# A change to a kernel

A Trainium2 kernel in raw Bass. Each change is traced through the code before it is run; then its result is given, and at the end why.

## The inputs

From the reference program:

~~~python
kernel_name = 'mk_dlrm_tower_d1_rec_r8_7f3dee'
~~~

The reference program's inputs, by name, type and shape:

~~~text
r_dense_features: float32 [2048, 128]
ids: int32 [2048, 26]
tbl_0: float32 [125000, 128]
tbl_1: float32 [1000, 128]
tbl_2: float32 [12500, 128]
tbl_3: float32 [1000, 128]
tbl_4: float32 [1000, 128]
tbl_5: float32 [1250, 128]
tbl_6: float32 [12500, 128]
tbl_7: float32 [1250, 128]
tbl_8: float32 [12500, 128]
tbl_9: float32 [1000, 128]
tbl_10: float32 [12500, 128]
tbl_11: float32 [1000, 128]
tbl_12: float32 [1250, 128]
tbl_13: float32 [1250, 128]
tbl_14: float32 [12500, 128]
tbl_15: float32 [1250, 128]
tbl_16: float32 [1250, 128]
tbl_17: float32 [1000, 128]
tbl_18: float32 [1000, 128]
tbl_19: float32 [1250, 128]
tbl_20: float32 [1250, 128]
tbl_21: float32 [12500, 128]
tbl_22: float32 [12500, 128]
tbl_23: float32 [1250, 128]
tbl_24: float32 [1250, 128]
tbl_25: float32 [12500, 128]
W_top1: float32 [607, 512]
b_top1: float32 [512]
W_top2: float32 [512, 256]
b_top2: float32 [256]
W_top3: float32 [256, 1]
~~~

## The kernel

This version passes the check below.

~~~python
import concourse.bass as bass
from concourse import mybir
from contextlib import ExitStack
P = 128
TABLES = 26
F = TABLES + 1
HALF = F // 2
QUAD = 32
QUADS = P // QUAD
GROUP = 4
LOOKED_UP = 11
GATHERED = TABLES - LOOKED_UP
GROUPS = -(-GATHERED // GROUP)
LOOK_GROUPS = -(-LOOKED_UP // 2)
COLS = 4
COL_LOADS = -(-LOOKED_UP // COLS)
LOOK_FIRST = 3
SLOTS = 2
FLIP_BANKS = 3
MARK_SLOTS = 4
FEAT_PITCH = 28
F_PER_CHUNK = 9
CHUNKS = F // F_PER_CHUNK
CHUNK = F_PER_CHUNK * HALF
G_EXT = F + HALF
BANK = 512
def pair_index(i, j):
    return i * F - i * (i + 1) // 2 + (j - i - 1)
def feature_order(table_rows):
    by_size = sorted(range(TABLES), key=lambda t: table_rows[t])
    small = by_size[LOOKED_UP - 1::-1]
    return [t for t in range(TABLES) if t not in small] + small
def row_chunk(rows):
    return max(r for r in range(1, P + 1) if rows % r == 0)
def tower(nc, dense_columns, ids_by_sample, ids_in_pairs, row_numbers, tables, small_rows, eye, w1_pairs, w1, b1,
          w2, b2, w3, out):
    fp32, fp32r, i32 = mybir.dt.float32, mybir.dt.float32r, mybir.dt.int32
    ALU = mybir.AluOpType
    ACT = mybir.ActivationFunctionType
    batch, H1, H2 = dense_columns.shape[1], w1.shape[1], w2.shape[1]
    tiles = batch // P
    pairs = tiles // 2
    H1C, H2C = H1 // P, H2 // P
    PAIRS = F * (F - 1) // 2
    order = feature_order([t.shape[0] for t in tables])
    small = [tables[t] for t in order[GATHERED:]]
    R = [row_chunk(t.shape[0]) for t in small]
    N_CHUNKS = [t.shape[0] // r for t, r in zip(small, R)]
    MAX_CHUNKS = max(N_CHUNKS)
    FIRST_CHUNK = [sum(N_CHUNKS[:s]) for s in range(LOOKED_UP)]
    HALF_CHUNKS = -(-MAX_CHUNKS // 2)
    assert H1C == 4 and H2C == 2 and GROUPS == 4
    ctx = ExitStack()
    with ctx:
        def sb(name, shape, dt=fp32):
            return ctx.enter_context(nc.sbuf_tensor(name, shape, dt))
        def pb(name, shape):
            return ctx.enter_context(nc.psum_tensor(name, shape, fp32))
        def sem(name):
            return ctx.enter_context(nc.semaphore(name))
        idx = sb("idx", [P, tiles, TABLES], i32)
        dense_sb = sb("dense_sb", [P, 2, 2 * P])
        emb = sb("emb", [P, SLOTS, GATHERED * P])
        hi = [sb(f"hi_{s}", [P, N_CHUNKS[s], P], fp32r) for s in range(LOOKED_UP)]
        lo = [sb(f"lo_{s}", [P, N_CHUNKS[s], P], fp32r) for s in range(LOOKED_UP)]
        row_no = sb("row_no", [P, LOOKED_UP, MAX_CHUNKS])
        id_cols = sb("id_cols", [P, LOOKED_UP, 2 * P], i32)
        marks = sb("marks", [P, MARK_SLOTS, HALF_CHUNKS, 2 * P], fp32r)
        ident = sb("ident", [P, P])
        feats = sb("feats", [P, 2, P, FEAT_PITCH])
        dots = sb("dots", [P, G_EXT * QUAD])
        pair_dots = sb("pair_dots", [P, 2, F, HALF])
        xT = sb("xT", [P, CHUNKS, 2, P])
        w1p_sb = sb("w1p_sb", [P, CHUNKS, H1])
        w1d_sb = sb("w1d_sb", [P, H1])
        w2_sb = sb("w2_sb", [P, H1C, H2])
        w3_sb = sb("w3_sb", [P, H2C])
        b1_sb = sb("b1_sb", [P, H1C])
        b2_sb = sb("b2_sb", [P, H2C])
        hT = sb("hT", [P, H1C + H2C, 2 * P])
        y_sb = sb("y_sb", [1, 2, 2 * P])
        h1T, h2T = hT[:, 0:H1C, :], hT[:, H1C:H1C + H2C, :]
        IN_FEATS = 5
        whole = feats[:, :, :, :].rearrange("d u p f -> d (u p f)")
        places = [whole[:, MAX_CHUNKS * P * s:MAX_CHUNKS * P * (s + 1)].rearrange("p (c d) -> p c d", d=P)
                  for s in range(IN_FEATS)]
        places += [dots[:, :].rearrange("p (c d) -> p c d", d=P),
                   hT[:, :, :].rearrange("p c (u d) -> p (c u) d", d=P),
                   w1p_sb[:, :, :].rearrange("p c (u d) -> p (c u) d", d=P),
                   w2_sb[:, :, :].rearrange("p c (u d) -> p (c u) d", d=P)]
        PLACES = len(places)
        w1b_sb = xT[:, :, :, :].rearrange("p c u s -> p (c u s)")[:, 0:H1]
        def place(s):
            return s if s < PLACES else s - PLACES + IN_FEATS
        def waiting(s):
            return places[place(s)][:, 0:N_CHUNKS[s], :]
        flip_ps = pb("flip_ps", [P, FLIP_BANKS, GROUP, P])
        gram_ps = pb("gram_ps", [P, QUAD, QUAD])
        pairs_ps = pb("pairs_ps", [P, CHUNKS, P])
        mlp_ps = pb("mlp_ps", [P, 2, BANK])
        s_idx = [sem("first_idx_loaded"), sem("idx_loaded")]
        s_ident = sem("ident_loaded")
        s_weights = sem("weights_loaded")
        s_raw = [sem(f"raw_table_loaded_{v}") for v in range(PLACES)]
        s_rows = sem("row_numbers_loaded")
        s_cols = [sem(f"id_columns_loaded_{g}") for g in range(COL_LOADS)]
        s_emb = [[sem(f"gathered_{v}_{k}") for k in range(GROUPS)] for v in range(SLOTS)]
        s_dense = [sem(f"dense_loaded_{b}") for b in range(2)]
        s_dense_kept = sem("pairs_dense_kept")
        s_zeroed = sem("gram_psum_zeroed")
        s_hi = sem("tables_hi")
        s_lo = sem("tables_lo")
        s_marked = sem("half_tables_marked")
        s_looked = sem("half_tables_looked_up")
        s_flip = sem("groups_flipped")
        s_kept = [sem("even_tiles_groups_kept"), sem("odd_tiles_groups_kept")]
        s_found = sem("looked_up_groups_kept")
        s_gram = sem("tiles_grammed")
        s_blocks = sem("dots_transposed")
        s_unroll = sem("tiles_unrolled")
        s_pairs = sem("tiles_paired")
        s_xT = sem("tiles_in_xT")
        s_w1d = sem("w1_dense_summed")
        s_mm = sem("mlp_products")
        s_act = sem("mlp_activations")
        s_out = [sem(f"out_stored_{b}") for b in range(2)]
        block = ctx.enter_context(nc.Block())
        def features_in(k):
            return range(1 + GROUP * k, 1 + min(GROUP * (k + 1), GATHERED))
        def looked_in(k):
            return range(2 * k, min(2 * k + 2, LOOKED_UP))
        PER_PAIR = LOOK_GROUPS + 2 * GROUPS
        def turn_look(i, k):
            return k if i == 0 and k < LOOK_FIRST else GROUPS + PER_PAIR * i + k
        def turn_flip(t, k):
            if t == 0:
                return LOOK_FIRST + k
            i, even = (t - 1) // 2, (t - 1) % 2
            return GROUPS + PER_PAIR * i + LOOK_GROUPS + GROUPS * even + k
        emptied_by = {turn_look(i, k): (s_found, LOOK_GROUPS * i + k + 1)
                      for i in range(pairs) for k in range(LOOK_GROUPS)}
        emptied_by |= {turn_flip(t, k): (s_kept[t % 2], GROUPS * (t // 2) + k + 1)
                       for t in range(tiles) for k in range(GROUPS)}
        STEPS = H1C + H2C + 1
        def pace(t, n):
            if t == 0:
                return None
            i = (t - 2) // 2
            if t == 1:
                return s_looked, n + 2
            if t % 2 == 0:
                return s_looked, 2 * LOOKED_UP * i + n * 2 * LOOKED_UP // GATHERED
            flips = [(s_flip, GROUPS * (2 * i + 1) + k + 1) for k in range(GROUPS)]
            parts = [(s_mm, STEPS * (i - 1) + q + 1) for q in range(1, STEPS)] if i else []
            next_flips = [(s_flip, GROUPS * (2 * i + 2) + k + 1) for k in range(GROUPS)]
            places = flips + parts + next_flips
            return places[n * len(places) // GATHERED]
        @block.sync
        def _(sp):
            def load_columns(i, g):
                a, b = COLS * g, min(COLS * (g + 1), LOOKED_UP)
                sp.dma_start(id_cols[:, a:b, :], ids_in_pairs[i:i + 1, a:b, :].broadcast_to(
                    [P, b - a, 2 * P])).then_inc(s_cols[g], 16)
            def load_table(s):
                sp.dma_start(waiting(s), small_rows[:, FIRST_CHUNK[s]:FIRST_CHUNK[s] + N_CHUNKS[s], :]
                             ).then_inc(s_raw[place(s)], 16)
            def load_dense(i):
                sp.dma_start(dense_sb[:, i % 2, :], dense_columns[:, 2 * P * i:2 * P * (i + 1)]
                             ).then_inc(s_dense[i % 2], 16)
            def store(i):
                sp.wait_ge(s_act, STEPS * (i + 1))
                sp.dma_start(out[2 * P * i:2 * P * (i + 1), :].rearrange("p o -> o p"),
                             y_sb[:, i % 2, :]).then_inc(s_out[i % 2], 16)
            sp.dma_start(idx[:, 0, :], ids_by_sample[:, 0, :]).then_inc(s_idx[0], 16)
            load_table(0)
            load_columns(0, 0)
            sp.dma_start(row_no[:, :, :], row_numbers).then_inc(s_rows, 16)
            load_table(1)
            sp.dma_start(idx[:, 1:tiles, :], ids_by_sample[:, 1:tiles, :]).then_inc(s_idx[1], 16)
            sp.dma_start(ident[:, :], eye).then_inc(s_ident, 16)
            for s in range(2, LOOKED_UP):
                if s % COLS == 0:
                    load_columns(0, s // COLS)
                if s >= PLACES:
                    sp.wait_ge(s_lo, place(s) + 1)
                load_table(s)
            load_dense(0)
            load_dense(1)
            sp.dma_start(w1d_sb[:, :], w1[0:P, :]).then_inc(s_weights, 16)
            sp.dma_start(w1b_sb, w1[P + PAIRS:2 * P + PAIRS, :]).then_inc(s_weights, 16)
            sp.dma_start(w3_sb[:, :], w3).then_inc(s_weights, 16)
            sp.dma_start(b1_sb[:, :], b1).then_inc(s_weights, 16)
            sp.dma_start(b2_sb[:, :], b2).then_inc(s_weights, 16)
            sp.wait_ge(s_lo, LOOKED_UP)
            sp.dma_start(w2_sb[:, :, :], w2.rearrange("(c p) n -> p c n", p=P)).then_inc(s_weights, 16)
            sp.dma_start(w1p_sb[0:CHUNK, :, :], w1_pairs).then_inc(s_weights, 16)
            for i in range(1, pairs):
                for g in range(COL_LOADS):
                    sp.wait_ge(s_marked, 2 * LOOKED_UP * (i - 1) + 2 * min(COLS * (g + 1), LOOKED_UP))
                    load_columns(i, g)
                if i >= 2:
                    sp.wait_ge(s_mm, STEPS * (i - 2) + H1C)
                    load_dense(i)
                    store(i - 2)
            store(pairs - 2)
            store(pairs - 1)
            for b in range(2):
                sp.wait_ge(s_out[b], 16 * pairs // 2)
        @block.gpsimd
        def _(pool):
            for t in range(tiles):
                v = t % SLOTS
                if t < 2:
                    pool.wait_ge(s_idx[t], 16)
                for k in range(GROUPS):
                    if t >= SLOTS:
                        pool.wait_ge(s_flip, GROUPS * (t - SLOTS) + k + 1)
                    for f in features_in(k):
                        if pace(t, f - 1):
                            pool.wait_ge(*pace(t, f - 1))
                        nc.gpsimd.indirect_dma_start(
                            emb[:, v, (f - 1) * P:f * P], None, tables[order[f - 1]][:, :],
                            bass.IndirectOffsetOnAxis(ap=idx[:, t, order[f - 1]:order[f - 1] + 1], axis=0),
                        ).then_inc(s_emb[v][k], 16)
        @block.tensor
        def _(pe):
            def await_bank(m):
                if m >= FLIP_BANKS:
                    pe.wait_ge(*emptied_by[m - FLIP_BANKS])
            def flip(t, k):
                v, m = t % SLOTS, turn_flip(t, k)
                await_bank(m)
                pe.wait_ge(s_emb[v][k], 16 * len(features_in(k)) * (t // SLOTS + 1))
                for f in features_in(k):
                    last = nc.tensor.transpose(flip_ps[:, m % FLIP_BANKS, (f - 1) % GROUP, :], emb[:, v, (f - 1) * P:f * P],
                                               ident[:, :])
                last.then_inc(s_flip, 1)
            def look_up(i, k):
                m = turn_look(i, k)
                await_bank(m)
                for s in looked_in(k):
                    half = N_CHUNKS[s] // 2
                    if i == 0:
                        pe.wait_ge(s_lo, s + 1)
                    for x in range(2):
                        h = 2 * s + x
                        pe.wait_ge(s_marked, 2 * LOOKED_UP * i + h + 1)
                        for c in range(half):
                            for part in (hi, lo):
                                last = nc.tensor.matmul(
                                    flip_ps[:, m % FLIP_BANKS, 2 * (s % 2):2 * (s % 2) + 2, :],
                                    part[s][0:R[s], half * x + c, :],
                                    marks[0:R[s], h % MARK_SLOTS, c, :],
                                    start=(x == 0 and c == 0 and part is hi),
                                    stop=(x == 1 and c == half - 1 and part is lo))
                        last.then_inc(s_looked, 1)
            def gram(t, part):
                u = t % 2
                if part == 0:
                    pe.wait_ge(s_kept[u], GROUPS * (t // 2 + 1))
                    pe.wait_ge(s_found, LOOK_GROUPS * (t // 2 + 1))
                    pe.wait_ge(s_dense_kept, t // 2 + 1)
                    if t:
                        pe.wait_ge(s_blocks, 2 * t)
                for n in range(QUAD // 4 * part, QUAD // 4 * (part + 1)):
                    for j in range(QUADS):
                        row = feats[:, u, QUAD * j + n, 0:F]
                        last = nc.tensor.matmul(gram_ps[QUAD * j:QUAD * j + F, n, 0:F], row, row,
                                                start=True, stop=True)
                if part == 3:
                    last.then_inc(s_gram, 1)
            def pair_rows(t):
                pe.wait_ge(s_unroll, t + 1)
                if t:
                    pe.wait_ge(s_xT, t)
                rows = pair_dots[:, t % 2, :, :].rearrange("p f k -> p (f k)")
                for c in range(CHUNKS):
                    last = nc.tensor.transpose(pairs_ps[0:CHUNK, c, :], rows[:, CHUNK * c:CHUNK * (c + 1)],
                                               ident[:, :])
                last.then_inc(s_pairs, 1)
            def layer(i, q):
                bank = mlp_ps[:, q % 2, 0:2 * P]
                if q != 1 and (i or q):
                    pe.wait_ge(s_act, STEPS * i + max(q - 1, 0))
                if q < H1C:
                    for c in range(CHUNKS):
                        nc.tensor.matmul(bank, w1p_sb[0:CHUNK, c, q * P:(q + 1) * P],
                                         xT[0:CHUNK, c, :, :], start=(c == 0), stop=False)
                    last = nc.tensor.matmul(bank, w1d_sb[:, q * P:(q + 1) * P],
                                            dense_sb[:, i % 2, :], start=False, stop=True)
                else:
                    for c in range(H1C):
                        if q == H1C:
                            pe.wait_ge(s_act, STEPS * i + c + 1)
                        last = nc.tensor.matmul(bank, w2_sb[:, c, (q - H1C) * P:(q - H1C + 1) * P],
                                                h1T[:, c, :], start=(c == 0), stop=(c == H1C - 1))
                last.then_inc(s_mm, 1)
            def first_layer(i, chunks=range(H1C)):
                for q in chunks:
                    if q == 0:
                        pe.wait_ge(s_xT, 2 * i + 2)
                    layer(i, q)
            def second_layer(i):
                for q in range(H2C):
                    layer(i, H1C + q)
            def third_layer(i):
                for c in range(H2C):
                    pe.wait_ge(s_act, STEPS * i + H1C + c + 1)
                    last = nc.tensor.matmul(mlp_ps[0:1, 0, 0:2 * P], w3_sb[:, c:c + 1], h2T[:, c, :],
                                            start=(c == 0), stop=(c == H2C - 1))
                last.then_inc(s_mm, 1)
            def looking_up(i, groups=range(LOOK_GROUPS)):
                for k in groups:
                    look_up(i, k)
                    if i and k == 1:
                        pair_rows(2 * i - 1)
            def weave(t):
                for part in range(4):
                    gram(t, part)
                    flip(t + 1, part)
            def layers(i):
                first_layer(i - 1, range(1, 3))
                pair_rows(2 * i)
                first_layer(i - 1, range(3, H1C))
                second_layer(i - 1)
                third_layer(i - 1)
            pe.wait_ge(s_ident, 16)
            pe.wait_ge(s_zeroed, 1)
            looking_up(0, range(LOOK_FIRST))
            for k in range(GROUPS):
                flip(0, k)
            looking_up(0, range(LOOK_FIRST, LOOK_GROUPS))
            weave(0)
            pair_rows(0)
            weave(1)
            pe.wait_ge(s_weights, 16 * 7)
            pe.wait_ge(s_w1d, 1)
            last = pairs - 1
            for i in range(1, pairs):
                looking_up(i)
                first_layer(i - 1, range(0, 1))
                weave(2 * i)
                if i < last:
                    layers(i)
                    weave(2 * i + 1)
            first_layer(last - 1, range(1, 2))
            gram(tiles - 1, 0)
            first_layer(last - 1, range(2, 3))
            gram(tiles - 1, 1)
            pair_rows(tiles - 2)
            gram(tiles - 1, 2)
            gram(tiles - 1, 3)
            first_layer(last - 1, range(3, H1C))
            second_layer(last - 1)
            pair_rows(tiles - 1)
            third_layer(last - 1)
            first_layer(last)
            second_layer(last)
            third_layer(last)
        def keep_flipped(engine, copy, t, k):
            u, m, n = t % 2, turn_flip(t, k), len(features_in(k))
            engine.wait_ge(s_flip, GROUPS * t + k + 1)
            copy(feats[:, u, :, 1 + GROUP * k:1 + GROUP * k + n],
                 flip_ps[:, m % FLIP_BANKS, 0:n, :].rearrange("d f p -> d p f")).then_inc(s_kept[u], 1)
        @block.vector
        def _(dve):
            def lay_out(t):
                dve.wait_ge(s_gram, t + 1)
                if t:
                    dve.wait_ge(s_unroll, t)
                for g0, n in ((0, F), (F, HALF)):
                    nc.vector.transpose(
                        dots[:, g0 * QUAD:(g0 + n) * QUAD].rearrange("p (g f) -> p g f", f=QUAD),
                        gram_ps[:, :, 0:n].rearrange("p n g -> p g n")).then_inc(s_blocks, 1)
                dve.wait_ge(s_blocks, 2 * (t + 1))
                if t >= 2:
                    dve.wait_ge(s_pairs, t - 1)
                src = bass.AP(tensor=dots, offset=QUAD, ap=[[G_EXT * QUAD, P], [QUAD + 1, F], [QUAD, HALF]])
                nc.vector.tensor_copy(pair_dots[:, t % 2, :, :], src).then_inc(s_unroll, 1)
            def mark(i, h):
                s, x = h // 2, h % 2
                half = N_CHUNKS[s] // 2
                if h % (2 * COLS) == 0:
                    dve.wait_ge(s_cols[s // COLS], 16 * (i + 1))
                g = 2 * LOOKED_UP * i + h
                if g >= MARK_SLOTS:
                    dve.wait_ge(s_looked, g - MARK_SLOTS + 1)
                for c in range(half):
                    last = nc.vector.tensor_scalar(
                        marks[0:R[s], h % MARK_SLOTS, c, :], id_cols[0:R[s], s, :],
                        row_no[0:R[s], s, half * x + c:half * x + c + 1], None, ALU.is_equal)
                last.then_inc(s_marked, 1)
            def split_lo(s):
                dve.wait_ge(s_hi, s + 1)
                nc.vector.tensor_tensor(lo[s][0:R[s], :, :], waiting(s)[0:R[s], :, :], hi[s][0:R[s], :, :].bitcast(fp32),
                                        ALU.subtract).then_inc(s_lo, 1)
            def mark_table(i, s):
                if i == 0:
                    split_lo(s)
                mark(i, 2 * s)
                mark(i, 2 * s + 1)
            nc.vector.memset(gram_ps[:, :, :], 0.0).then_inc(s_zeroed, 1)
            dve.wait_ge(s_rows, 16)
            mark_table(0, 0)
            mark_table(0, 1)
            for i in range(pairs):
                if i:
                    lay_out(2 * i - 1)
                for s in range(2, LOOKED_UP):
                    mark_table(i, s)
                if i == 0:
                    dve.wait_ge(s_weights, 16 * 7)
                    nc.vector.tensor_tensor(w1d_sb[:, :], w1d_sb[:, :], w1b_sb, ALU.add).then_inc(s_w1d, 1)
                lay_out(2 * i)
                if i + 1 < pairs:
                    mark_table(i + 1, 0)
                    mark_table(i + 1, 1)
            lay_out(tiles - 1)
        @block.scalar
        def _(act):
            def keep(t, k):
                keep_flipped(act, nc.scalar.copy, t, k)
            def keep_looked(i, k):
                m, f, n = turn_look(i, k), 1 + GATHERED + 2 * k, len(looked_in(k))
                act.wait_ge(s_looked, 2 * (LOOKED_UP * i + looked_in(k)[-1] + 1))
                nc.scalar.copy(feats[:, :, :, f:f + n].rearrange("d u p f -> d f u p"),
                               flip_ps[:, m % FLIP_BANKS, 0:2 * n, :].rearrange("d (f u) p -> d f u p", u=2)
                               ).then_inc(s_found, 1)
            def keep_dense(i):
                act.wait_ge(s_dense[i % 2], 16 * (i // 2 + 1))
                if i:
                    act.wait_ge(s_gram, 2 * i)
                nc.scalar.copy(feats[:, :, :, 0], dense_sb[:, i % 2, :].rearrange(
                    "d (u p) -> d u p", u=2)).then_inc(s_dense_kept, 1)
            def keep_pairs(t):
                if t >= 2:
                    act.wait_ge(s_mm, STEPS * (t // 2 - 1) + H1C)
                act.wait_ge(s_pairs, t + 1)
                nc.scalar.copy(xT[0:CHUNK, :, t % 2, :], pairs_ps[0:CHUNK, :, :]).then_inc(s_xT, 1)
            def activate(i, chunks):
                for q in chunks:
                    act.wait_ge(s_mm, STEPS * i + q + 1)
                    h, b, c = (h1T, b1_sb, q) if q < H1C else (h2T, b2_sb, q - H1C)
                    nc.scalar.activation(h[:, c, :], mlp_ps[:, q % 2, 0:2 * P], ACT.Relu,
                                         bias=b[:, c:c + 1]).then_inc(s_act, 1)
            def keep_y(i):
                act.wait_ge(s_mm, STEPS * (i + 1))
                if i >= 2:
                    act.wait_ge(s_out[i % 2], 16 * (i // 2))
                nc.scalar.copy(y_sb[:, i % 2, :], mlp_ps[0:1, 0, 0:2 * P]).then_inc(s_act, 1)
            SECOND_LAYER = range(H1C, H1C + H2C)
            for s in range(LOOKED_UP):
                act.wait_ge(s_raw[place(s)], 16 * (1 if s < PLACES else 2))
                nc.scalar.copy(hi[s][0:R[s], :, :], waiting(s)[0:R[s], :, :]).then_inc(s_hi, 1)
                if s == IN_FEATS + 1:
                    act.wait_ge(s_lo, IN_FEATS)
                    keep_looked(0, 0)
                if s == IN_FEATS + 3:
                    keep_looked(0, 1)
            keep_looked(0, 2)
            keep_dense(0)
            for k in range(GROUPS):
                keep(0, k)
            for k in range(LOOK_FIRST, LOOK_GROUPS):
                keep_looked(0, k)
            for i in range(pairs):
                if i:
                    keep_looked(i, 0)
                    keep_dense(i)
                    keep_looked(i, 1)
                    keep_pairs(2 * i - 1)
                    for k in range(2, LOOK_GROUPS):
                        keep_looked(i, k)
                    if i == 1:
                        act.wait_ge(s_weights, 16 * 7)
                    activate(i - 1, range(0, 1))
                for k in range(GROUPS):
                    keep(2 * i + 1, k)
                if i:
                    activate(i - 1, range(1, 3))
                keep_pairs(2 * i)
                if i:
                    activate(i - 1, range(3, H1C))
                    activate(i - 1, SECOND_LAYER)
                if i < pairs - 1:
                    if i:
                        keep_y(i - 1)
                    for k in range(GROUPS):
                        keep(2 * i + 2, k)
            keep_pairs(tiles - 1)
            keep_y(pairs - 2)
            activate(pairs - 1, range(H1C))
            activate(pairs - 1, SECOND_LAYER)
            keep_y(pairs - 1)
def kernel(**inputs):
    import numpy as np
    import concourse.bacc as bacc
    from concourse.bass_utils import run_bass_kernel_spmd
    nc = bacc.Bacc("TRN2", target_bir_lowering=False, num_devices=1)
    arrays = {}
    def dram(name, a):
        a = np.ascontiguousarray(a)
        arrays[name] = a
        return nc.dram_tensor(name, a.shape, mybir.dt.from_np(a.dtype), kind="ExternalInput").ap()
    dense = np.asarray(inputs["r_dense_features"])
    ids_a = np.asarray(inputs["ids"])
    tables = [dram(f"tbl_{f}", inputs[f"tbl_{f}"]) for f in range(TABLES)]
    order = feature_order([t.shape[0] for t in tables])
    small = order[GATHERED:]
    tiles = dense.shape[0] // P
    ids_by_sample = dram("ids_by_sample", ids_a.reshape(tiles, P, TABLES).transpose(1, 0, 2))
    ids_in_pairs = ids_a[:, small].reshape(tiles // 2, 2 * P, LOOKED_UP).transpose(0, 2, 1)
    n_chunks = np.array([tables[t].shape[0] // row_chunk(tables[t].shape[0]) for t in small])
    chunk = np.arange(n_chunks.max())
    row_numbers = (np.arange(P)[:, None, None] * n_chunks[:, None] + chunk).astype(np.float32)
    w1 = np.asarray(inputs["W_top1"])
    place = [0] + [t + 1 for t in order]
    rows = np.empty((F_PER_CHUNK, HALF, CHUNKS), np.int64)
    for f in range(F):
        for k in range(1, HALF + 1):
            i, j = sorted((place[f], place[(f + k) % F]))
            rows[f % F_PER_CHUNK, k - 1, f // F_PER_CHUNK] = P + pair_index(i, j)
    w1_pairs = w1[rows.reshape(CHUNK, CHUNKS)]
    small_rows = np.zeros((P, n_chunks.sum(), P), np.float32)
    for s, t in enumerate(small):
        rows_of = np.asarray(inputs[f"tbl_{t}"]).reshape(-1, n_chunks[s], P)
        small_rows[0:len(rows_of), n_chunks[:s].sum():n_chunks[:s + 1].sum(), :] = rows_of
    def columns(a):
        return np.asarray(a).reshape(-1, P).T
    out = nc.dram_tensor("out_y", (dense.shape[0], 1), mybir.dt.float32, kind="ExternalOutput").ap()
    tower(nc, dram("dense_columns", dense.T), ids_by_sample, dram("ids_in_pairs", ids_in_pairs), dram("row_numbers", row_numbers), tables,
          dram("small_rows", small_rows), dram("eye", np.eye(P, dtype=np.float32)), dram("w1_pairs", w1_pairs),
          dram("w1", w1), dram("b1", columns(inputs["b_top1"])), dram("w2", inputs["W_top2"]),
          dram("b2", columns(inputs["b_top2"])), dram("w3", columns(inputs["W_top3"])), out)
    r = run_bass_kernel_spmd(nc, [arrays], core_ids=[0])
    return r.results[0]["out_y"]
~~~

## The check

Each version is built for the chip and then run in the instruction-level simulator with its race detector on. The run must end, and the outputs must be finite and agree with the reference within bounds. A version can fail by a data race, a semaphore race, a deadlock, NaN or inf, wrong values, a read of memory that it has not written, or a refusal by the build. The simulator fills memory that was never written with NaN and refuses most reads of bytes that still belong to an earlier tile. The race detector takes semaphore waits and drains, with what follows from them, as order. Queue order serves between TensorE's matmuls and transposes, except in the row-tile case below; on another engine it does not order a compute instruction's write after an earlier compute instruction's read, whatever the distance. It also counts as data races, when nothing orders them, two engines on one PSUM bank and 32-partition quadrant, reads included; two matmuls from different row tiles of one tiling mode into one bank and quadrant; and two Pool instructions in which different Q7 cores both read or both write the same 16 partitions, the cores being counted from each operand's start partition. A wait on an engine's compute instruction covers its earlier compute instructions. Most reads of SBUF or PSUM bytes last written under another tensor's name are refused, padding included.

## Change 1, to the kernel above

~~~diff
--- before.py
+++ after.py
@@ -103,6 +103,7 @@
         s_weights = sem("weights_loaded")
         s_raw = [sem(f"raw_table_loaded_{v}") for v in range(PLACES)]
         s_rows = sem("row_numbers_loaded")
+        s_numbers = sem("id_columns_made_fp32")
         s_cols = [sem(f"id_columns_loaded_{g}") for g in range(COL_LOADS)]
         s_emb = [[sem(f"gathered_{v}_{k}") for k in range(GROUPS)] for v in range(SLOTS)]
         s_dense = [sem(f"dense_loaded_{b}") for b in range(2)]
@@ -127,40 +128,45 @@
         block = ctx.enter_context(nc.Block())
         def features_in(k):
             return range(1 + GROUP * k, 1 + min(GROUP * (k + 1), GATHERED))
+        def columns_in(g):
+            return slice(COLS * g, min(COLS * (g + 1), LOOKED_UP))
         def looked_in(k):
             return range(2 * k, min(2 * k + 2, LOOKED_UP))
-        PER_PAIR = LOOK_GROUPS + 2 * GROUPS
+        turns = []
+        for i in range(pairs):
+            early = LOOK_FIRST
+            turns += [("look", i, k) for k in range(early)]
+            turns += [("flip", 2 * i, k) for k in range(GROUPS)] if i < 2 else []
+            turns += [("look", i, k) for k in range(early, LOOK_GROUPS)]
+            turns += [("flip", 2 * i + 1, k) for k in range(GROUPS)]
+            turns += [("flip", 2 * i + 2, k) for k in range(GROUPS)] if 1 <= i < pairs - 1 else []
+        turn_of = {what: m for m, what in enumerate(turns)}
         def turn_look(i, k):
-            return k if i == 0 and k < LOOK_FIRST else GROUPS + PER_PAIR * i + k
+            return turn_of["look", i, k]
         def turn_flip(t, k):
-            if t == 0:
-                return LOOK_FIRST + k
-            i, even = (t - 1) // 2, (t - 1) % 2
-            return GROUPS + PER_PAIR * i + LOOK_GROUPS + GROUPS * even + k
+            return turn_of["flip", t, k]
         emptied_by = {turn_look(i, k): (s_found, LOOK_GROUPS * i + k + 1)
                       for i in range(pairs) for k in range(LOOK_GROUPS)}
         emptied_by |= {turn_flip(t, k): (s_kept[t % 2], GROUPS * (t // 2) + k + 1)
                        for t in range(tiles) for k in range(GROUPS)}
         STEPS = H1C + H2C + 1
         def pace(t, n):
-            if t == 0:
+            i = (t - 2) // 2
+            if t < 4:
                 return None
-            i = (t - 2) // 2
-            if t == 1:
-                return s_looked, n + 2
             if t % 2 == 0:
                 return s_looked, 2 * LOOKED_UP * i + n * 2 * LOOKED_UP // GATHERED
             flips = [(s_flip, GROUPS * (2 * i + 1) + k + 1) for k in range(GROUPS)]
-            parts = [(s_mm, STEPS * (i - 1) + q + 1) for q in range(1, STEPS)] if i else []
+            parts = [(s_mm, STEPS * (i - 1) + q + 1) for q in range(1, STEPS)]
             next_flips = [(s_flip, GROUPS * (2 * i + 2) + k + 1) for k in range(GROUPS)]
             places = flips + parts + next_flips
             return places[n * len(places) // GATHERED]
         @block.sync
         def _(sp):
             def load_columns(i, g):
-                a, b = COLS * g, min(COLS * (g + 1), LOOKED_UP)
-                sp.dma_start(id_cols[:, a:b, :], ids_in_pairs[i:i + 1, a:b, :].broadcast_to(
-                    [P, b - a, 2 * P])).then_inc(s_cols[g], 16)
+                of = columns_in(g)
+                sp.dma_start(id_cols[:, of, :], ids_in_pairs[i:i + 1, of, :].broadcast_to(
+                    [P, of.stop - of.start, 2 * P])).then_inc(s_cols[g], 16)
             def load_table(s):
                 sp.dma_start(waiting(s), small_rows[:, FIRST_CHUNK[s]:FIRST_CHUNK[s] + N_CHUNKS[s], :]
                              ).then_inc(s_raw[place(s)], 16)
@@ -172,8 +178,8 @@
                 sp.dma_start(out[2 * P * i:2 * P * (i + 1), :].rearrange("p o -> o p"),
                              y_sb[:, i % 2, :]).then_inc(s_out[i % 2], 16)
             sp.dma_start(idx[:, 0, :], ids_by_sample[:, 0, :]).then_inc(s_idx[0], 16)
+            load_columns(0, 0)
             load_table(0)
-            load_columns(0, 0)
             sp.dma_start(row_no[:, :, :], row_numbers).then_inc(s_rows, 16)
             load_table(1)
             sp.dma_start(idx[:, 1:tiles, :], ids_by_sample[:, 1:tiles, :]).then_inc(s_idx[1], 16)
@@ -196,7 +202,7 @@
             sp.dma_start(w1p_sb[0:CHUNK, :, :], w1_pairs).then_inc(s_weights, 16)
             for i in range(1, pairs):
                 for g in range(COL_LOADS):
-                    sp.wait_ge(s_marked, 2 * LOOKED_UP * (i - 1) + 2 * min(COLS * (g + 1), LOOKED_UP))
+                    sp.wait_ge(s_marked, 2 * LOOKED_UP * (i - 1) + 2 * columns_in(g).stop)
                     load_columns(i, g)
                 if i >= 2:
                     sp.wait_ge(s_mm, STEPS * (i - 2) + H1C)
@@ -300,8 +306,8 @@
                     if q == 0:
                         pe.wait_ge(s_xT, 2 * i + 2)
                     layer(i, q)
-            def second_layer(i):
-                for q in range(H2C):
+            def second_layer(i, chunks=range(H2C)):
+                for q in chunks:
                     layer(i, H1C + q)
             def third_layer(i):
                 for c in range(H2C):
@@ -314,43 +320,50 @@
                     look_up(i, k)
                     if i and k == 1:
                         pair_rows(2 * i - 1)
-            def weave(t):
-                for part in range(4):
+            def weave(t, parts):
+                for part in parts:
                     gram(t, part)
                     flip(t + 1, part)
-            def layers(i):
-                first_layer(i - 1, range(1, 3))
-                pair_rows(2 * i)
-                first_layer(i - 1, range(3, H1C))
-                second_layer(i - 1)
-                third_layer(i - 1)
-            pe.wait_ge(s_ident, 16)
+            FIRST, SECOND = range(2), range(2, 4)
             pe.wait_ge(s_zeroed, 1)
-            looking_up(0, range(LOOK_FIRST))
-            for k in range(GROUPS):
-                flip(0, k)
-            looking_up(0, range(LOOK_FIRST, LOOK_GROUPS))
-            weave(0)
-            pair_rows(0)
-            weave(1)
+            for i in range(2):
+                looking_up(i, range(LOOK_FIRST))
+                if i == 0:
+                    pe.wait_ge(s_ident, 16)
+                for k in range(GROUPS):
+                    flip(2 * i, k)
+                looking_up(i, range(LOOK_FIRST, LOOK_GROUPS))
+                if i == 0:
+                    weave(0, range(4))
+                    for part in range(4):
+                        gram(1, part)
+                    pair_rows(0)
             pe.wait_ge(s_weights, 16 * 7)
             pe.wait_ge(s_w1d, 1)
             last = pairs - 1
             for i in range(1, pairs):
-                looking_up(i)
+                if i >= 2:
+                    looking_up(i)
                 first_layer(i - 1, range(0, 1))
-                weave(2 * i)
+                weave(2 * i, FIRST)
+                first_layer(i - 1, range(1, 2))
+                weave(2 * i, SECOND)
                 if i < last:
-                    layers(i)
-                    weave(2 * i + 1)
-            first_layer(last - 1, range(1, 2))
+                    first_layer(i - 1, range(2, 3))
+                    pair_rows(2 * i)
+                    first_layer(i - 1, range(3, H1C))
+                    second_layer(i - 1, range(0, 1))
+                    weave(2 * i + 1, FIRST)
+                    second_layer(i - 1, range(1, 2))
+                    weave(2 * i + 1, SECOND)
+                    third_layer(i - 1)
+            first_layer(last - 1, range(2, 3))
             gram(tiles - 1, 0)
-            first_layer(last - 1, range(2, 3))
             gram(tiles - 1, 1)
             pair_rows(tiles - 2)
+            first_layer(last - 1, range(3, H1C))
             gram(tiles - 1, 2)
             gram(tiles - 1, 3)
-            first_layer(last - 1, range(3, H1C))
             second_layer(last - 1)
             pair_rows(tiles - 1)
             third_layer(last - 1)
@@ -381,13 +394,13 @@
                 s, x = h // 2, h % 2
                 half = N_CHUNKS[s] // 2
                 if h % (2 * COLS) == 0:
-                    dve.wait_ge(s_cols[s // COLS], 16 * (i + 1))
+                    dve.wait_ge(s_numbers, COL_LOADS * i + s // COLS + 1)
                 g = 2 * LOOKED_UP * i + h
                 if g >= MARK_SLOTS:
                     dve.wait_ge(s_looked, g - MARK_SLOTS + 1)
                 for c in range(half):
                     last = nc.vector.tensor_scalar(
-                        marks[0:R[s], h % MARK_SLOTS, c, :], id_cols[0:R[s], s, :],
+                        marks[0:R[s], h % MARK_SLOTS, c, :], id_cols[0:R[s], s, :].bitcast(fp32),
                         row_no[0:R[s], s, half * x + c:half * x + c + 1], None, ALU.is_equal)
                 last.then_inc(s_marked, 1)
             def split_lo(s):
@@ -395,22 +408,25 @@
                 nc.vector.tensor_tensor(lo[s][0:R[s], :, :], waiting(s)[0:R[s], :, :], hi[s][0:R[s], :, :].bitcast(fp32),
                                         ALU.subtract).then_inc(s_lo, 1)
             def mark_table(i, s):
-                if i == 0:
-                    split_lo(s)
                 mark(i, 2 * s)
                 mark(i, 2 * s + 1)
             nc.vector.memset(gram_ps[:, :, :], 0.0).then_inc(s_zeroed, 1)
-            dve.wait_ge(s_rows, 16)
-            mark_table(0, 0)
-            mark_table(0, 1)
-            for i in range(pairs):
-                if i:
+            for s in range(LOOKED_UP):
+                split_lo(s)
+                if s == 0:
+                    dve.wait_ge(s_rows, 16)
+                mark_table(0, s)
+            mark_table(1, 0)
+            mark_table(1, 1)
+            lay_out(0)
+            lay_out(1)
+            dve.wait_ge(s_weights, 16 * 7)
+            nc.vector.tensor_tensor(w1d_sb[:, :], w1d_sb[:, :], w1b_sb, ALU.add).then_inc(s_w1d, 1)
+            for i in range(1, pairs):
+                if i >= 2:
                     lay_out(2 * i - 1)
                 for s in range(2, LOOKED_UP):
                     mark_table(i, s)
-                if i == 0:
-                    dve.wait_ge(s_weights, 16 * 7)
-                    nc.vector.tensor_tensor(w1d_sb[:, :], w1d_sb[:, :], w1b_sb, ALU.add).then_inc(s_w1d, 1)
                 lay_out(2 * i)
                 if i + 1 < pairs:
                     mark_table(i + 1, 0)
@@ -426,6 +442,10 @@
                 nc.scalar.copy(feats[:, :, :, f:f + n].rearrange("d u p f -> d f u p"),
                                flip_ps[:, m % FLIP_BANKS, 0:2 * n, :].rearrange("d (f u) p -> d f u p", u=2)
                                ).then_inc(s_found, 1)
+            def make_numbers(i, g):
+                act.wait_ge(s_cols[g], 16 * (i + 1))
+                of = columns_in(g)
+                nc.scalar.copy(id_cols[:, of, :].bitcast(fp32), id_cols[:, of, :]).then_inc(s_numbers, 1)
             def keep_dense(i):
                 act.wait_ge(s_dense[i % 2], 16 * (i // 2 + 1))
                 if i:
@@ -448,8 +468,19 @@
                 if i >= 2:
                     act.wait_ge(s_out[i % 2], 16 * (i // 2))
                 nc.scalar.copy(y_sb[:, i % 2, :], mlp_ps[0:1, 0, 0:2 * P]).then_inc(s_act, 1)
-            SECOND_LAYER = range(H1C, H1C + H2C)
+            def keep_lookups(i, groups):
+                for k in groups:
+                    keep_looked(i, k)
+                    if i and k == 0:
+                        keep_dense(i)
+                    if i and k == 1:
+                        keep_pairs(2 * i - 1)
+            def keep_all(t, groups=range(GROUPS)):
+                for k in groups:
+                    keep(t, k)
             for s in range(LOOKED_UP):
+                if s % COLS == 0:
+                    make_numbers(0, s // COLS)
                 act.wait_ge(s_raw[place(s)], 16 * (1 if s < PLACES else 2))
                 nc.scalar.copy(hi[s][0:R[s], :, :], waiting(s)[0:R[s], :, :]).then_inc(s_hi, 1)
                 if s == IN_FEATS + 1:
@@ -459,38 +490,40 @@
                     keep_looked(0, 1)
             keep_looked(0, 2)
             keep_dense(0)
-            for k in range(GROUPS):
-                keep(0, k)
-            for k in range(LOOK_FIRST, LOOK_GROUPS):
-                keep_looked(0, k)
-            for i in range(pairs):
-                if i:
-                    keep_looked(i, 0)
-                    keep_dense(i)
-                    keep_looked(i, 1)
-                    keep_pairs(2 * i - 1)
-                    for k in range(2, LOOK_GROUPS):
-                        keep_looked(i, k)
-                    if i == 1:
-                        act.wait_ge(s_weights, 16 * 7)
-                    activate(i - 1, range(0, 1))
-                for k in range(GROUPS):
-                    keep(2 * i + 1, k)
-                if i:
-                    activate(i - 1, range(1, 3))
+            keep_all(0)
+            keep_lookups(0, range(LOOK_FIRST, LOOK_GROUPS))
+            make_numbers(1, 0)
+            keep_all(1)
+            make_numbers(1, 1)
+            make_numbers(1, 2)
+            keep_pairs(0)
+            keep_lookups(1, range(LOOK_FIRST))
+            keep_all(2)
+            keep_lookups(1, range(LOOK_FIRST, LOOK_GROUPS))
+            act.wait_ge(s_weights, 16 * 7)
+            for i in range(1, pairs):
+                if i >= 2:
+                    keep_lookups(i, range(LOOK_GROUPS))
+                activate(i - 1, range(0, 1))
+                keep_all(2 * i + 1, range(2))
+                activate(i - 1, range(1, 2))
+                keep_all(2 * i + 1, range(2, GROUPS))
+                if i + 1 < pairs:
+                    make_numbers(i + 1, 0)
+                activate(i - 1, range(2, 3))
                 keep_pairs(2 * i)
-                if i:
-                    activate(i - 1, range(3, H1C))
-                    activate(i - 1, SECOND_LAYER)
-                if i < pairs - 1:
-                    if i:
-                        keep_y(i - 1)
-                    for k in range(GROUPS):
-                        keep(2 * i + 2, k)
+                activate(i - 1, range(3, H1C + 1))
+                if i + 1 < pairs:
+                    make_numbers(i + 1, 1)
+                    keep_all(2 * i + 2, range(2))
+                    activate(i - 1, range(H1C + 1, H1C + H2C))
+                    keep_all(2 * i + 2, range(2, GROUPS))
+                    keep_y(i - 1)
+                    make_numbers(i + 1, 2)
+            activate(pairs - 2, range(H1C + 1, H1C + H2C))
             keep_pairs(tiles - 1)
             keep_y(pairs - 2)
-            activate(pairs - 1, range(H1C))
-            activate(pairs - 1, SECOND_LAYER)
+            activate(pairs - 1, range(H1C + H2C))
             keep_y(pairs - 1)
 def kernel(**inputs):
     import numpy as np
~~~

### Trace

1. The hunks in order.
 - A new semaphore `s_numbers`.
 - `columns_in(g)`, a helper slice. `turns`/`turn_of` replace the closed formulas for `flip_ps` bank turns.
 - `pace` returns None for t < 4, so gathers into `emb` run less throttled.
 - sync: `load_columns(0, 0)` moves ahead of `load_table(0)`, and slices come from `columns_in`.
 - tensor: `second_layer` takes chunks. `weave` takes parts. Pair 1's early lookups and `flip(2, k)` move before the loop, and the layers of pair i-1 are interleaved with weaves.
 - vector: `mark` waits on `s_numbers` and reads `id_cols` bitcast to fp32. `split_lo` leaves `mark_table`. `mark_table(1, 0..1)`, `lay_out(0)` and `lay_out(1)` now stand before the `w1d_sb` add.
 - scalar: `make_numbers` converts `id_cols` in place, and the keep order is rebuilt.

2. Do the bank turns match the order in which TensorE issues? PE for i=0 issues look 0-2, flip(0), look 3-5, and flip(1) inside `weave(0, range(4))`. `turns` gives m = 0-2, 3-6, 7-9, 10-13. For i=1 PE issues look 0-2, flip(2), look 3-5, flip(3) in weave(2), and flip(4) in weave(3). The list has flip(2i) only for `i < 2` and flip(2i+2) for `1 <= i < pairs - 1`, the same order. For i=2 it is looks, flip(5), flip(6), again equal. At the last pair flip(2i+2) is absent from both. The turns agree, and `emptied_by` counts follow the ACT order of k and t.

3. Does `id_cols` have its writers ordered? `load_columns` increments `s_cols[g]`; `make_numbers(i, g)` waits `16 * (i + 1)`, then copies int32 to fp32 over the same bytes at the same width, element onto element. DVE waits `COL_LOADS * i + s // COLS + 1`; with COL_LOADS = 3 that is 1, 2, 3 for i=0 and 4, 5, 6 for i=1, matching the ACT order (0,0),(0,1),(0,2),(1,0)... The reload waits `s_marked` at `22 * (i - 1) + 2 * columns_in(g).stop`, after the marks that waited for the conversion. Every pair of accesses has a semaphore between it.

4. Does the start deadlock? DVE's `mark` for g=16 (table 8) waits `s_looked` 13, which is `look_up(0, 3)`. PE reaches that after flip(0), whose m=6 waits `s_kept[0]` 1. ACT's `keep(0, 0)` comes after hi(10), which needs the second load of place 6. SP issues that after `s_lo` 7, and `split_lo(6)` precedes mark of table 8. ACT's `keep_looked(0, 0)` waits `s_lo` 5, and `split_lo(4)` sits behind marks needing only `s_looked` 4. The chain is open-ended, with no cycle.

5. `mark_table(1, 0)` on DVE waits `s_numbers` 4. ACT's `make_numbers(1, 0)` waits `s_cols[0]` 32; SP issues that load after `s_lo` 11 and `s_marked` 8. ACT stands there after `keep_lookups(0, range(3, 6))`, which needs only `s_looked` 22. `gram(1, 0)` then waits `s_blocks` 2 from `lay_out(0)`, reachable after mark(1, 3), which needs `s_looked` 22. No cycle here either.

6. Are `feats` writes safe? `keep_looked(1, 0)` writes both u after `s_looked` 24 or more, which PE raises after `gram(1, 3)`. The Trainium skill's TensorE page says matmuls complete in program order, so the reads of gram(0) and gram(1) are over. `keep(2, k)` waits flip(2), which is later still. Nothing is open here.

7. Are the gathers safe unpaced? For t=1 the slot `emb[:, 1]` is fresh. For t=2 and 3 `pool.wait_ge(s_flip, GROUPS * (t - SLOTS) + k + 1)` remains. For t=5 the `s_mm` waits 2 to 7 belong to the layers of pair 0, issued before flip(5). That closes.

8. Next, the move of the `w1d_sb` add. Its operands are `w1d_sb` and `w1b_sb`, and the latter is no tensor of its own: `w1b_sb = xT[:, :, :, :].rearrange("p c u s -> p (c u s)")[:, 0:H1]`. `xT` is [128, 3, 2, 128], 768 columns; H1 = 512 covers chunks 0 and 1, u = 0 and 1. A DMA fills it, counted in `s_weights`.

 Who else writes those bytes? `keep_pairs(t)` on ACT: `nc.scalar.copy(xT[0:CHUNK, :, t % 2, :], ...)`, partitions 0 to 116, all three chunks. For t=0 it writes columns 0-127 and 256-383 of the alias, inside what the add reads.

 What orders the add before that write? `keep_pairs(0)` waits only `s_pairs` 1. That comes from `pair_rows(0)`, which waits `s_unroll` 1, from the copy in `lay_out(0)`. In the kernel before the change the add stood before `lay_out(2 * i)` for i=0, so `s_unroll` 1 covered the earlier add. Now the DVE order is `lay_out(0)`, `lay_out(1)`, `dve.wait_ge(s_weights, 16 * 7)`, add. `s_unroll` 1 and 2 both come before the add.

9. Could another path close it? ACT's earlier waits are `s_cols`, `s_raw`, `s_lo`, `s_looked`, `s_dense` and `s_flip`; none is `s_w1d`. Only PE waits `s_w1d`, by `pe.wait_ge(s_w1d, 1)`, after `pair_rows(0)` and after `pair_rows(1)` inside `looking_up(1, range(LOOK_FIRST))`. ACT's `act.wait_ge(s_weights, 16 * 7)` stands after `keep_pairs(0)` and `keep_pairs(1)`. In the other direction, the add waits `s_weights`, raised by DMAs, and `lay_out(1)` waits `s_gram` 2 and `s_unroll` 1, neither of which follows `keep_pairs(0)`. So the ACT write of `xT` and the DVE read of `w1b_sb` are unordered.

10. The DMA load of `w1b_sb` into `xT` has lost its cover by `s_weights`. `keep_pairs(0)` no longer stands behind any wait on `s_weights`, since DVE's wait now comes after `lay_out(0)`. `s_lo` waits do not cover it, but ACT waits `s_cols[0]` 32 in `make_numbers(1, 0)`, before `keep_pairs(0)`: it is raised by a later DMA of SP's queue on the same 16 engines, and the DMA page says that an engine's increment lands after every earlier write from that engine. So this is not a second unordered pair on the same bytes.

11. Would values go wrong too? If ACT writes first, the add takes pair dots for w1's bias block and `w1d_sb` is wrong. If the add is first, values hold. Either way the detector sees unordered accesses.

12. The remaining places, briefly. The `layer` waits `s_act` at `STEPS * i + q - 1` follow the ACT order of `activate`, with `keep_y` last for each pair. Splitting `second_layer` keeps the q order. These are clean.

13. Weighing: the `xT` overlap is unordered on every schedule, and it is met at `keep_pairs(0)` against the add, before any output exists. Wrong values are only possible and come later. The forecast is a data race.

Verdict before the run: it fails with a data race (chance of passing: 4 in 100).

### Result

The version failed with a data race.

~~~text
RaceCondition: Single-core race (core 0)
READ(xT) without proper synchronization with prior op WRITE(xT) which is Activation instruction #33, but this READ is only synchronized with Activation instructions through #30.
Prior Instruction I-6918 : ACT TensorCopy wait:S[tiles_paired]>=1 out=[dt.float32@xT_set:[[768, 117], [256, 3], [1, 128]]] in=[dt.float32@pairs_ps_set:[[384, 117], [1, 384]]]  update:S[tiles_in_xT]++1
Current Instruction I-5929 : DVE TensorTensor wait:S[weights_loaded]>=112 out=[dt.float32@w1d_sb_set:[[512, 128], [1, 512]]] in=[dt.float32@w1d_sb_set:[[512, 128], [1, 512]], dt.float32@xT_set:[[768, 128], [1, 512]]] op=AluOpType.add  update:S[w1_dense_summed]++1
~~~

## Trying a fix

Steps 8 and 9 found this: the WRITE is `keep_pairs(0)`, waiting `tiles_paired` 1, and the READ is the `w1d_sb` add, waiting `weights_loaded` 112. Moving the add ahead of `lay_out(0)` lets `s_unroll` 1 cover it and also step 10's load, without delaying ACT further.

~~~diff
--- before.py
+++ after.py
@@ -419,8 +419,8 @@
             mark_table(1, 0)
             mark_table(1, 1)
+            dve.wait_ge(s_weights, 16 * 7)
+            nc.vector.tensor_tensor(w1d_sb[:, :], w1d_sb[:, :], w1b_sb, ALU.add).then_inc(s_w1d, 1)
             lay_out(0)
             lay_out(1)
-            dve.wait_ge(s_weights, 16 * 7)
-            nc.vector.tensor_tensor(w1d_sb[:, :], w1d_sb[:, :], w1b_sb, ALU.add).then_inc(s_w1d, 1)
             for i in range(1, pairs):
                 if i >= 2:
~~~

The unroll copy in `lay_out(0)` now follows the add, so `s_unroll` 1, `s_pairs` 1 and `keep_pairs(0)` follow both the read and the DMA load. The new wait closes no cycle: SP issues all seven weight loads after only `s_lo` 11, reached before `mark_table(1, 0)`. No count changes. The remaining risk is a second fault hidden by the first in the rebuilt ACT and PE order; a recount found none. Chance of passing: 90 in 100.

The patched version passed the check.

The run confirms the forecast and supports the new order in the simulator; the patched version was not run on a chip. The patch cures the fault. It gives up running `lay_out(0)` and `lay_out(1)` ahead of the weight loads. "without delaying ACT further" is false: `keep_pairs(0)` now follows the add and all seven weight loads, through `s_unroll` 1 and `s_pairs` 1. An ACT wait for `s_w1d` 1 before `keep_pairs(0)` would be another place.

## Why change 1 failed

The deciding rule is in the check: between two engines, only semaphore waits and drains, with what follows from them, order accesses. The Trainium skill's overview agrees that unsynchronised engines are a real hazard. The original kernel ran the add before `lay_out(0)`, so its unroll increment covered the read. On a chip (not run), an ACT write landing before the add would put pair dots into `w1d_sb`.

The trace in hindsight. The forecast was right. Steps 8 and 9 decided it, and the message confirms their pair.

Three details are false. Step 1 says that `flip(2, k)` moves before the loop, but it already stood there, in `weave(1)`; what moves before the loop is all of pair 1's lookups. Step 11 calls the block in `w1b_sb` a bias block, but it is rows `P + PAIRS` to `2 * P + PAIRS` of `w1`, and the bias is `b1`. Step 12 gives the `layer` wait as "`STEPS * i + q - 1`". The code has `max(q - 1, 0)`, so q = 0 waits `STEPS * i` where i > 0, and q = 1 has no such wait. The finding does not rest on these.

Step 10's pair, the DMA fill of `w1b_sb` against `keep_pairs(0)`, is not in the message. In the patched version it is ordered by `s_weights` too, since DVE waits it at `16 * 7` before `lay_out(0)`. The pass of that version, which keeps the new bank turns, conversions and gather pacing, supports steps 2 to 7 in the simulator.

To carry over. When an instruction moves later on its engine, list every view of the buffers it reads, and check that each later writer of those bytes is still ordered after the moved instruction, directly or through other waits. Weights parked in a working buffer lose their protection if the add that consumes them slips behind the increment that releases that buffer's next writer and nothing else orders that writer after the add.
